# A change to a kernel

A Trainium2 kernel in raw Bass. Each change is traced through the code before it is run; then its result is given, and at the end why.

## The inputs

From the reference program:

~~~python
kernel_name = 'mk_decoder_preln_d1_seqx_r4_e64f81'
~~~

The reference program's inputs, by name, type and shape:

~~~text
x: float32 [8, 256, 512]
ctx_2048: float32 [8, 256, 512]
L0_attn_Wq: float32 [512, 512]
L0_attn_Wk: float32 [512, 128]
L0_attn_Wv: float32 [512, 128]
L0_attn_Wo: float32 [512, 512]
L0_xattn_ssm_kernel: float32 [32, 512]
L0_xattn_D: float32 [32]
L0_ffn_w_gate: float32 [2048, 512]
L0_ffn_w_up: float32 [2048, 512]
L0_ffn_w_down: float32 [512, 2048]
L0_ffn_subln_weight: float32 [2048]
~~~

## The kernel

This version passes the check below. Parts that the changes do not touch are left out, as marked.

~~~python
from contextlib import ExitStack
import concourse.bass as bass
from concourse import mybir
ALU = mybir.AluOpType
ACT = mybir.ActivationFunctionType
AX = mybir.AxisListType
BF16 = mybir.dt.bfloat16
F32 = mybir.dt.float32
F32R = mybir.dt.float32r
I32 = mybir.dt.int32
P = 128
B, T, C = 8, 256, 512
TT = T // P
CK = C // P
HKV, G, DH = 4, 4, 32
HQ = HKV * G
NV = TT * HKV
H2, HD = 32, 8
L = C
LB = L // P
PAIRS = HD * (HD + 1) // 2
WIDE = 64
CW = HD + HD // 2
SHIFTS = 3
EW = CW
KROW = 640
FF = 2048
NT = B * TT
WCH = 12
PIECES = WCH * FF // C
LN_EPS, RMS_EPS, SUB_EPS, Q_EPS = 1e-5, 1.1920929e-07, 1e-6, 1e-5
RSQRT_GUESS = float(0x5F3759DF)
MAGIC = 12582912.0
class Signal:
    def __init__(self, sem, per):
        self.sem, self.per = sem, per
    def at(self, turn, n):
        return turn * self.per + n
def wait(eng, signal, turn, n):
    eng.wait_ge(signal.sem, signal.at(turn, n))
def apart(eng):
    eng.nop(nofuse=True)
def some(n):
    return not isinstance(n, int) or n > 0
def spread(ap, n):
    return ap[:, :, None].broadcast_to([ap.shape[0], ap.shape[1], n])
def attention(nc, ctx, m, x, ctxt, wq, wv, wo, ssm, dskip, wall, krows):
    def sb(name, shape, dt=F32):
        return ctx.enter_context(nc.sbuf_tensor(name, shape, dt))
    def sig(name, per=1):
        return Signal(ctx.enter_context(nc.semaphore(name)), per)
    NH = NV + TT * HQ
# ... lines 53 to 75 left out
    SB, MB, OB, TB = m.ps[:, 0:2, :], m.ps[:, 2:4, :], m.ps[:, 4:6, :], m.ps[:, 6:8, :]
# ... lines 77 to 93 left out
    def score(n):
        return n // 4, n // 2 % 2, n % 2
    block = ctx.enter_context(nc.Block())
    @block.sync
    def _(sp):
        def spread_q(i):
            wait(sp, s_qhi, i, 2)
            wait(sp, s_qlo, i, 2)
            for kv in range(HKV):
                for row in range(4):
                    sp.dma_start(qx[row * DH:(row + 1) * DH, kv, :], qpart[row % 2][kv * DH:(kv + 1) * DH, :]
                                 ).then_inc(d_qx[kv].sem, 16)
# ... lines 106 to 123 left out
        spread_q(1)
        with sp.Fori(2, B - 1) as i:
            spread_q(i)
            for r in range(2):
# ... lines 128 to 141 left out
    def _(pe):
        def x_transpose(i, t):
            wait(pe, s_xn, i, t + 1)
            for k in range(CK):
                mm = pe.transpose(TB[:, t, k * P:(k + 1) * P], xn[:, t, k * P:(k + 1) * P], m.ident[:])
            mm.then_inc(s_xt.sem, 1)
        def v(i, t):
            wait(pe, s_xte, i, t + 1)
            for k in range(CK):
                mm = pe.matmul(TB[:, 0, t * P:(t + 1) * P], xt[:, k, t * P:(t + 1) * P], wv_s[:, k, :],
                               start=(k == 0), stop=(k == CK - 1))
            if t == TT - 1:
                mm.then_inc(s_v.sem, 1)
        def q(i, t, k, bank=MB):
            mm = pe.matmul(bank[:, t, :], xt[:, k, t * P:(t + 1) * P], wq_s[:, k, :],
                           start=(k == 0), stop=(k == CK - 1))
            if k == CK - 1:
                mm.then_inc(s_q.sem, 1)
        def qk_transpose(i, after=True):
            wait(pe, s_klo, i, 1)
            for t in range(TT):
                wait(pe, s_qn, i, t + 1)
                if after:
                    wait(pe, s_q2e, i - 2, t + 1)
                for k in range(CK):
# ... lines 167 to 174 left out
        def scores(i, n):
            kv, s, gp = score(n)
            if n % 4 == 0:
                wait(pe, d_qx[kv], i, 4 * 16)
            if n % 8 == 0:
                wait(pe, s_kx, i, n // 8 + 1)
            if n >= 2:
                wait(pe, s_e, i, n - 1)
            pe.matmul(SB[:, n % 2, :], kx[:, kv, s * P:(s + 1) * P].bitcast(F32R),
                      qx[:, kv, gp * C:(gp + 1) * C].bitcast(F32R), start=True, stop=True).then_inc(s_sc.sem, 1)
        def q2_transpose(i, t, has_next=True):
            wait(pe, s_xn2, i, t + 1)
            if has_next:
                wait(pe, s_klo, i + 2, 1)
            for k in range(CK):
                mm = pe.transpose(TB[:, t, k * P:(k + 1) * P], xn2[:, t, k * P:(k + 1) * P], m.ident[:])
            mm.then_inc(s_q2t.sem, 1)
# ... lines 192 to 200 left out
        def sum_values(i):
            wait(pe, s_vo, i, 1)
            for gp in range(2):
                for s in range(TT):
                    for kv in range(HKV):
                        mm = pe.matmul(OB[kv * DH:(kv + 1) * DH, gp, :], vo[:, s, kv * DH:(kv + 1) * DH],
                                       pt[:, s, kv, gp * C:(gp + 1) * C], start=(s == 0), stop=(s == TT - 1))
                mm.then_inc(s_pv.sem, 1)
        def project(i, first):
            if first:
                pe.wait_ge(d_wo.sem, 16)
            for t in range(TT):
# ... lines 213 to 217 left out
                mm.then_inc(s_wo.sem, 1)
        def turn(i, has_prev=True, has_next=True):
            makes_next = has_prev and has_next
            scores(i, 0)
            scores(i, 1)
            for t in range(TT):
                if makes_next:
                    x_transpose(i + 1, t)
                scores(i, 2 + t)
            for t in range(TT):
                if makes_next:
                    v(i + 1, t)
                scores(i, 4 + t)
            for n in range(TT * CK):
                if makes_next:
                    q(i + 1, n // CK, n % CK)
                scores(i, 6 + n)
            for t in range(TT):
                scores(i, 14 + t)
            sum_weights(i)
            for t in range(TT):
                if has_prev:
                    q2_transpose(i - 1, t, has_next)
            if not has_prev:
                wait(pe, s_qn, i + 1, 2)
            sum_values(i)
            if has_next:
                qk_transpose(i + 1, after=has_prev)
            else:
                pe.wait_ge(c_sum.sem, 1)
                pe.matmul(MB[:, 0, 0:3], m.ones[:], wsum[:], start=True, stop=True).then_inc(c_tot.sem, 1)
            project(i, not has_prev)
        pe.wait_ge(c_ident.sem, 2)
# ... lines 251 to 262 left out
        for k in range(CK):
            q(1, 0, k, bank=OB)
        qk_transpose(0, after=False)
        for k in range(CK):
            q(1, 1, k, bank=OB)
        wait(pe, s_qlo, 0, 2)
        for t in range(TT):
            v(1, t)
        turn(0, has_prev=False)
        with pe.Fori(1, B - 2) as i:
            turn(i)
        turn(B - 2)
# ... lines 275 to 283 left out
    def _(act):
        def x_out(i, t):
            wait(act, s_xt, i, t + 1)
            act.copy(xt[:, :, t * P:(t + 1) * P], TB[:, t, :].rearrange("p (k t) -> p k t", k=CK)
                     ).then_inc(s_xte.sem, 1)
        def v_out(i, first=False):
# ... lines 290 to 297 left out
            act.copy(vn.rearrange("p t n -> p (t n)"), v).then_inc(s_vn.sem, 1)
        def q_square(i, t, bank=MB):
            wait(act, s_q, i, t + 1)
            act.activation(sq[:, TT * P + t * C:TT * P + (t + 1) * C], bank[:, t, :], ACT.Square
                           ).then_inc(s_sq.sem, 1)
        def qk_out(i):
# ... lines 304 to 311 left out
        def exponential(i, n):
            kv, s, gp = score(n)
            if n == 0:
                wait(act, s_ks, i, 1)
            wait(act, s_sc, i, n + 1)
            c = s * HKV + kv
            act.activation(pt[:, s, kv, gp * C:(gp + 1) * C], SB[:, n % 2, :],
                           ACT.Exp, scale=kscale[:, c:c + 1]).then_inc(s_e.sem, 1)
        def q2_out(i, t):
            wait(act, s_q2t, i, t + 1)
            act.copy(m.qo.rearrange("p l b n -> p l (b n)")[:, :, bass.ds(i * T + t * P, P)],
                     TB[:, t, :].rearrange("p (k t) -> p k t", k=CK)).then_inc(s_q2e.sem, 1)
        def project(i, has_prev):
            for t in range(TT):
                wait(act, s_wo, i, t + 1)
                if t == 0 and has_prev:
                    wait(act, s_sso, i - 1, 2)
                elif t == 1:
                    wait(act, s_sso, i, 1)
                act.activation(osq[:], OB[:, t, :], ACT.Square, accum_out=sso[:, t:t + 1]
                               ).then_inc(s_sso.sem, 1)
        def weight_sums(i):
            for r in range(2):
                act.wait_ge(d_ws[r].sem, i * 16)
                act.activation(wst[:, r, :], wst[:, r, :], ACT.Abs,
                               accum_out=m.wabs[:, bass.ds((i - 1) * 2 + r, 1)]).then_inc(s_abs.sem, 1)
        def turn(i, has_prev=True, has_next=True):
            makes_next = has_prev and has_next
            exponential(i, 0)
            exponential(i, 1)
            for t in range(TT):
                if makes_next:
                    x_out(i + 1, t)
                exponential(i, 2 + t)
            exponential(i, 4)
            if makes_next:
                v_out(i + 1)
            for n in range(5, 10):
                exponential(i, n)
            if makes_next:
                q_square(i + 1, 0)
            for n in range(10, 13):
                exponential(i, n)
            if makes_next:
                q_square(i + 1, 1)
            for n in range(13, 16):
                exponential(i, n)
            for t in range(TT):
                if has_prev:
                    q2_out(i - 1, t)
            if has_next:
                if has_prev:
                    weight_sums(i)
                qk_out(i + 1)
            project(i, has_prev)
        for t in range(TT):
            x_out(0, t)
        v_out(0, first=True)
        for t in range(TT):
            q_square(0, t)
# ... lines 372 to 376 left out
        for t in range(TT):
            q_square(1, t, bank=OB)
        turn(0, has_prev=False)
        with act.Fori(1, B - 2) as i:
            turn(i)
        turn(B - 2)
# ... lines 383 to 386 left out
    def _(dve):
        def row(i, t):
            return m.x[:, bass.ds(t * B + i, 1), :].rearrange("p o c -> p (o c)")
# ... lines 390 to 399 left out
        def rows_in(i, first=False):
            layer_norm_stats(i, stats, mv, ve1, s_bn1, s_mv1, s_ve1)
            wait(dve, s_rs1, i, 1)
            for t in range(TT):
                if not first:
                    wait(dve, s_xt, i - 1, t + 1)
                nc.vector.tensor_scalar(xn[:, t, :], row(i, t), mv[:, t, 0:1], rs1[:, t:t + 1],
                                        ALU.subtract, ALU.mult).then_inc(s_xn.sem, 1)
        def k_low(i):
            wait(dve, s_khi, i, 1)
            wait(dve, s_vn, i, 1)
            nc.vector.tensor_tensor(kparts[:, :, 1, :, :].bitcast(F32R),
                                    TB[:, 0, 0:TT * P].rearrange("p (n d) -> p n d", d=DH)[:, :, None, :]
                                    .broadcast_to([P, NV, 2, DH]),
                                    kparts[:, :, 0, :, :], ALU.subtract).then_inc(s_klo.sem, 1)
        def qk_norms(i):
            for part, (lo, hi) in enumerate(((0, NV + HQ), (NV + HQ, NH))):
                wait(dve, s_sq, i, part + 2)
                nc.vector.tensor_reduce(ssq[:, lo:hi], sq[:, lo * DH:hi * DH].rearrange("p (n d) -> p n d", d=DH),
                                        AX.X, ALU.add).then_inc(s_ssq.sem, 1)
            wait(dve, s_ssq, i, 2)
            nc.vector.tensor_scalar(ve2[:], ssq[:], 1.0 / DH, RMS_EPS, ALU.mult, ALU.add).then_inc(s_ve2.sem, 1)
# ... lines 422 to 427 left out
            for k in range(3):
# ... lines 429 to 433 left out
                nc.vector.scalar_tensor_tensor(rqk[:], nt[:], 1.5, rqk[:], ALU.add, ALU.mult).then_inc(s_nr.sem, 1)
        def q_normalise(i, bank=MB):
            wait(dve, s_nr, i, 11)
            for t in range(TT):
                nc.vector.tensor_tensor(qn[:, t, :].rearrange("p (h d) -> p h d", d=DH),
                                        bank[:, t, :].rearrange("p (h d) -> p h d", d=DH),
                                        spread(rqk[:, NV + t * HQ:NV + (t + 1) * HQ], DH), ALU.mult
                                        ).then_inc(s_qn.sem, 1)
        def k_scales(i, first=False):
            if not first:
                wait(dve, s_e, i - 1, 16)
            nc.vector.tensor_scalar(kscale[:], rqk[:, 0:NV], 1.0, None, ALU.mult).then_inc(s_ks.sem, 1)
        def q_low(i):
            for t in range(TT):
                low, high = (qp.rearrange("p (g t) -> p g t", g=G)[:, :, t * P:(t + 1) * P]
                             for qp in (qpart[1], qpart[0]))
                wait(dve, s_qhi, i, t + 1)
                nc.vector.tensor_tensor(low.bitcast(F32R), TB[:, t, :].rearrange("p (k t) -> p k t", k=CK), high,
                                        ALU.subtract).then_inc(s_qlo.sem, 1)
        y = yt.rearrange("p g t -> p (g t)")
        def invert_sums(i, gp):
            wait(dve, s_den, i, gp + 1)
            nc.vector.reciprocal(y[:, gp * C:(gp + 1) * C], SB[:, gp, :]).then_inc(s_rd.sem, 1)
        def outputs(i, gp):
            wait(dve, s_pv, i, gp + 1)
            wait(dve, s_rd, i, gp + 1)
            nc.vector.tensor_tensor(y[:, gp * C:(gp + 1) * C], OB[:, gp, :], y[:, gp * C:(gp + 1) * C], ALU.mult
                                    ).then_inc(s_y.sem, 1)
# ... lines 462 to 474 left out
        def weight_sums():
            dve.wait_ge(s_abs.sem, WCH)
            nc.vector.tensor_reduce(wsum[:], m.wabs.rearrange("p (w k) -> p w k", w=3), AX.X, ALU.add
                                    ).then_inc(c_sum.sem, 1)
        def weight_means():
            dve.wait_ge(c_tot.sem, 1)
            nc.vector.tensor_scalar(m.wmean[:], MB[:, 0, 0:3], 1.0 / (FF * C), Q_EPS, ALU.mult, ALU.max
                                    ).then_inc(c_mean.sem, 1)
            dve.wait_ge(c_mean.sem, 1)
            nc.vector.reciprocal(wrec[:], m.wmean[:]).then_inc(c_scale.sem, 1)
            dve.wait_ge(c_scale.sem, 1)
            nc.vector.tensor_copy(m.wscale.rearrange("p (w k) -> p w k", w=3), spread(wrec[:], PIECES // 3))
        def turn(i, has_prev=True, has_next=True, rows=True):
            if has_next:
                k_low(i + 1)
                if rows:
                    rows_in(i + 2)
                qk_norms(i + 1)
                if not has_prev:
                    q_normalise(i + 1, bank=OB)
            else:
                weight_sums()
            invert_sums(i, 0)
            if has_next:
                if has_prev:
                    q_normalise(i + 1)
                k_scales(i + 1)
            outputs(i, 0)
            invert_sums(i, 1)
            outputs(i, 1)
            if has_next:
                q_low(i + 1)
            else:
                weight_means()
            residual(i)
# ... lines 510 to 515 left out
        dve.wait_ge(d_x0.sem, 16)
        rows_in(0, first=True)
        k_low(0)
        dve.wait_ge(d_x1.sem, 16)
        rows_in(1)
        qk_norms(0)
        q_normalise(0)
        k_scales(0, first=True)
        q_low(0)
        dve.wait_ge(d_x.sem, TT * 16)
        dve.wait_ge(d_k.sem, 32)
        nc.vector.tensor_tensor(kp[:, P - 1:P], kp[:, P - 1:P], dk[:], ALU.add).then_inc(c_kp.sem, 1)
        turn(0, has_prev=False)
        with dve.Fori(1, B - 2) as i:
            turn(i)
        turn(B - 2, rows=False)
        turn(B - 1, has_next=False)
    @block.gpsimd
    def _(pool):
        def power(out, var, signal_in, signal_out, i):
            wait(pool, signal_in, i, 1)
            nc.gpsimd.tensor_tensor(out[:], var[:], half[:], ALU.pow).then_inc(signal_out.sem, 1)
        def values(i, first=False):
            wait(pool, s_vn, i, 1)
            if not first:
                wait(pool, s_pv, i - 1, 2)
            apart(pool)
            nc.gpsimd.tensor_copy(vo[:], vn[:]).then_inc(s_vo.sem, 1)
        def turn(i, has_next=True, rows=True):
            if rows:
                power(rs1, ve1, s_ve1, s_rs1, i + 2)
            if has_next:
                values(i + 1)
            power(ro, ve3, s_ve3, s_ro, i)
            power(rs4, ve4, s_ve4, s_rs4, i)
# ... lines 551 to 555 left out
        power(rs1, ve1, s_ve1, s_rs1, 0)
        values(0, first=True)
        power(rs1, ve1, s_ve1, s_rs1, 1)
        turn(0)
        with pool.Fori(1, B - 2) as i:
            turn(i)
        turn(B - 2, rows=False)
# ... lines 563 to 567 left out
def load_toeplitz(eng, m, krows, h, r):
    eng.dma_start(m.toep[r][:], bass.AP(krows.tensor, h * KROW, [[1, P], [1, L]])).then_inc(m.d_toep[r].sem, 16)
def load_context(eng, m, ctxt, h, r):
    eng.dma_start(m.ctx[r].rearrange("p n d -> p (n d)"), ctxt[bass.ds(h, 1)].rearrange("o p n -> (o p) n")
                  ).then_inc(m.d_ctx[r].sem, 16)
def window(t, at, *dims):
    return bass.AP(t.tensor, t.offset + at, [t.ap[0], *[list(d) for d in dims]])
def context_products(nc, m, r, first):
    c, kv = m.ctx[r][:], m.kv[r].rearrange("p l (b s) -> p (l b) s", s=PAIRS)
    n = HD // 2 - first
    whole = nc.gpsimd.tensor_tensor(window(kv, first, (PAIRS, LB * B), (1, n), (HD // 2, HD)),
                                    window(c, 0, (CW, LB * B), (0, n), (1, HD)),
                                    window(c, first, (CW, LB * B), (1, n), (1, HD)), ALU.mult)
    if first == 0:
        whole.then_inc(m.s_sq.sem, 1)
    return nc.gpsimd.tensor_tensor(kv[:, :, HD * HD // 2:PAIRS], c[:, :, 0:HD // 2], c[:, :, HD // 2:HD], ALU.mult)
def convolutions(pe, m, r):
    for lb in range(LB):
        for d in range(lb + 1):
            mm = pe.matmul(m.ps[:, LB * r + lb, :].rearrange("p (b s) -> p b s", s=WIDE)[:, :, 0:PAIRS],
                           m.toep[r][:, d * P:(d + 1) * P],
                           m.kv[r][:, lb - d, :].rearrange("p (b s) -> p b s", s=PAIRS),
                           start=(d == 0), stop=(d == lb))
    return mm
def convolve(nc, ctx, m, ctxt, wall, krows):
    def sb(name, shape, dt=F32):
        return ctx.enter_context(nc.sbuf_tensor(name, shape, dt))
    def sig(name, per=1):
        return Signal(ctx.enter_context(nc.semaphore(name)), per)
    NB = LB * B
    wst = m.wst
    wt = m.wt.rearrange("p a (b n) -> p (a b) n", n=C)
    qo = m.qo.rearrange("p l b n -> p (l b) n")
    ys = [sb(f"ys{r}", [P, NB, SHIFTS, EW]) for r in range(2)]
# ... lines 602 to 608 left out
    PR, H = H2 // 2, HD // 2
    def sums(r):
        return m.ps[:, LB * r:LB * (r + 1), :].rearrange("p l (b s) -> p (l b) s", s=WIDE)
# ... lines 612 to 621 left out
    def add_up(dve, h, r):
        dve.wait_ge(s_z1.sem, h + 1)
        dve.wait_ge(s_z2.sem, h + 1)
        apart(dve)
        nc.vector.tensor_reduce(qo[:, :, bass.ds(h * HD, HD)], z[r][:], AX.X, ALU.add).then_inc(s_red.sem, 1)
    def sync(sp):
        def toeplitz(i, r):
            sp.wait_ge(m.s_conv.sem, 2 * i + r - 1)
            load_toeplitz(sp, m, krows, 2 * i + r, r)
        def context(i, r):
            sp.wait_ge(m.s_kv.sem, 2 * i + r - 1)
            sp.wait_ge(s_sq.sem, 2 * i + r - 1)
            load_context(sp, m, ctxt, 2 * i + r, r)
        def weights(i, s, first=False):
            if not first:
                sp.wait_ge(s_tern.sem, 3 * i + s - 2)
            sp.dma_start(wst[:, s, :], wall[bass.ds(3 * i + s, 1)].rearrange("o p n -> (o p) n")
                         ).then_inc(d_wc[s].sem, 16)
        for s in range(3):
            weights(0, s, first=True)
        with sp.Fori(1, PR - 1) as i:
            toeplitz(i, 0)
            context(i + 1, 0)
# ... lines 645 to 653 left out
    def gpsimd(pool):
# ... lines 655 to 663 left out
        def turn(i, r, first=False):
            h = 2 * i + r
            pool.wait_ge(m.s_conv.sem, h - 1)
            pool.wait_ge(m.d_ctx[r].sem, 16 * (i + 1))
            context_products(nc, m, r, 1).then_inc(m.s_kv.sem, 1)
            multiply_shifted(h - 2, r, first)
        for r in range(2):
            turn(1, r, first=True)
        with pool.Fori(2, PR) as i:
            for r in range(2):
                turn(i, r)
        for r in range(2):
            multiply_shifted(H2 - 2 + r, r)
    def tensor(pe):
        def conv(h, r, heads_loaded):
            pe.wait_ge(m.d_toep[r].sem, heads_loaded * 16)
            pe.wait_ge(m.s_kv.sem, h + 1)
            pe.wait_ge(s_sq.sem, h + 1)
            convolutions(pe, m, r).then_inc(m.s_conv.sem, 1)
        conv(1, 1, 1)
        with pe.Fori(1, PR) as i:
            for r in range(2):
                pe.wait_ge(s_z1.sem, 2 * i + r - 1)
                conv(2 * i + r, r, i + 1)
    def scalar(act):
        def empty(h, r, first=False):
            act.wait_ge(m.s_conv.sem, h + 1)
            if not first:
                act.wait_ge(s_z2.sem, h - 1)
            y = sums(r)[:, :, 0:H * HD].rearrange("p n (i d) -> p n d i", d=H)[:, :, 1:H, :]
            act.copy(ys[r][:, :, :, SHIFTS:SHIFTS + HD], y)
            act.copy(ys[r][:, :, :, 0:SHIFTS], y[:, :, :, HD - SHIFTS:HD]).then_inc(s_ys.sem, 1)
        def squares(h, r, loads):
            act.wait_ge(m.d_ctx[r].sem, loads * 16)
            act.activation(window(m.kv[r].rearrange("p l n -> p (l n)"), 0, (PAIRS, NB), (H, HD)),
                           m.ctx[r][:, :, 0:HD], ACT.Square).then_inc(s_sq.sem, 1)
        def double(h, r, first=False):
            if not first:
                act.wait_ge(s_z1.sem, h - 1)
                act.wait_ge(s_z2.sem, h - 1)
            act.copy(qd[r][:], qo[:, :, bass.ds(h * HD, HD)][:, :, None, :].broadcast_to([P, NB, 2, HD])
                     ).then_inc(s_qd.sem, 1)
        def ternary(i, s):
            n = 3 * i + s
            act.wait_ge(d_wc[s].sem, (i + 1) * 16)
            apart(act)
            act.activation(wst[:, s, :], wst[:, s, :], ACT.Identity, bias=m.magic[:, 0:1],
                           scale=m.wscale[:, bass.ds(n, 1)]).then_inc(s_rnd.sem, 1)
            act.wait_ge(s_rnd.sem, n + 1)
            apart(act)
            act.activation(wt[:, bass.ds(n, 1), :].rearrange("p o n -> p (o n)"),
                           wst[:, s, :], ACT.Sign, bias=m.magic[:, 1:2]).then_inc(s_tern.sem, 1)
        def turn(i, first=False):
            for r in range(2):
                empty(2 * i + r, r, first)
                squares(2 * i + r + 2, r, i + 2)
                ternary(i, 2 * r)
                double(2 * i + r + 2, r)
                if r == 0:
                    ternary(i, 1)
        for r in range(2):
            double(r, r, first=True)
        turn(0, first=True)
        with act.Fori(1, PR - 1) as i:
            turn(i)
        for r in range(2):
            empty(H2 - 2 + r, r)
        for s in range(3):
            ternary(PR - 1, s)
    def vector(dve):
        multiply(dve, 0, 0)
        multiply(dve, 1, 1)
        add_up(dve, 0, 0)
        with dve.Fori(1, PR - 1) as i:
            for r in range(2):
                dve.wait_ge(s_red.sem, 2 * i + r - 1)
                multiply(dve, 2 * i + r, r)
                add_up(dve, 2 * i + r - 1, 1 - r)
    return sync, tensor, scalar, vector, gpsimd, multiply, add_up
def ffn(nc, ctx, m, g, out, multiply, add_up):
    def sb(name, shape, dt=F32):
        return ctx.enter_context(nc.sbuf_tensor(name, shape, dt))
    def two(name, shape, dt=F32):
        return [sb(f"{name}{r}", shape, dt) for r in range(2)]
    def sig(name, per=1):
        return Signal(ctx.enter_context(nc.semaphore("f_" + name)), per)
    IC = FF // C
    FK = FF // P
    gate_w, up_w = m.wt[:, 0:4, :], m.wt[:, 4:8, :]
    down_w = m.wt[:, 8:12, :].rearrange("p a (b n) -> p (a b) n", n=C)
    qo = m.qo.rearrange("p l b n -> p l (b n)")
    toep, kv0, kv1 = m.toep, m.kv[0].rearrange("p l n -> p (l n)"), m.kv[1].rearrange("p l n -> p (l n)")
    ys = [y.rearrange("p n d e -> p (n d e)") for y in m.ys]
    gb = m.wst.rearrange("p a n -> p (a n)")
    identb = sb("identb", [P, P], BF16)
    half, w3 = sb("fhalf", [P, 1]), sb("w3", [P, 1])
    conv_part = sb("conv_part", [P, LB, P])
    st, mv, ve, rs = sb("st", [P, 6]), sb("mv3", [P, 2]), sb("ve", [P, 1]), sb("rs", [P, 1])
    xq32, xq = sb("xq32", [P, C])[:], two("xq", [P, C], BF16)
    mx, cl, rc, s127, cx, cx2 = (sb(n, [P, 1]) for n in ("mx", "cl", "rc", "s127", "cx", "cx2"))
    cf_all = sb("cf_all", [P, NT])
    xqt = two("xqt", [P, CK, P], BF16)
    rl, r2 = ([kv[:, r * C:(r + 1) * C] for r in range(2)] for kv in (kv0, kv1))
    a = [t[:] for t in toep]
    asq, ss = sb("asq", [P, C]), sb("ss", [P, IC])
    act_w = [m.big[:, 0:FF], m.big[:, FF:2 * FF]]
    act32 = m.big[:, 2 * FF:3 * FF]
    act8 = [y.bitcast(BF16)[:, 0:FF] for y in ys]
    act8t = two("act8t", [P, FK, P], BF16)
    mb4 = sb("mb4", [P, IC])
    cc, sm, var, r4, cr, mb, bm, rb, qs = (sb(n, [P, 1]) for n in (
        "cc", "sm", "var", "r4", "cr", "mb", "bm", "rb", "qs"))
    fd = two("fd", [P, 1])
    ot = two("ot", [P, C])
    GB, UB, TB, DB = m.ps[:, 0:2, :], m.ps[:, 2:4, :], m.ps[:, 4, :], m.ps[:, 7, :]
    xn = m.ps[:, 5, :]
    tbb = TB.bitcast(BF16)
    first_banks, first_rows = [GB[:, 0, :], GB[:, 1, :]], UB[:, 0, :].bitcast(BF16)
    d_g, c_ident, c_half, c_w3 = (sig(n) for n in ("g_in", "ident", "half", "w3"))
    s_turned, s_x2, s_bn, s_mv, s_ve, s_rs, s_xn = (sig(n) for n in (
        "turned", "x2", "bn", "mv", "ve", "rs", "xn"))
    s_mx, s_cl, s_rc, s_s127, s_cx, s_cx2, s_cf = (sig(n) for n in ("mx", "cl", "rc", "s127", "cx", "cx2", "cf"))
    s_x32, s_xq, s_xqt, s_xqe = (sig(n) for n in ("x32", "xq", "xqt", "xqe"))
    s_g, s_u, s_rl, s_r2, s_a, s_as, s_w, s_mb4 = (sig(n, IC) for n in ("g", "u", "rl", "r2", "a", "as", "w", "mb4"))
    s_sm, s_cc, s_var, s_r4, s_mb, s_cr, s_bm, s_rb, s_qs, s_fd = (sig(n) for n in (
        "sm", "cc", "var", "r4", "mb", "cr", "bm", "rb", "qs", "fd"))
    s_a32, s_a8, s_dn, s_fin = (sig(n) for n in ("a32", "a8", "dn", "fin"))
    d_a8t, d_xqt = ([sig(f"d_{n}{r}") for r in range(2)] for n in ("a8t", "xqt"))
    d_place = sig("d_place", 16)
    d_o = [sig("d_o0"), sig("d_o1")]
    outv = out.rearrange("b (t p) c -> (b t) p c", p=P)
    def schedule(turn, fori):
        turn(0, 0, after=False, last=False)
        turn(1, 1, last=False)
        turn(2, 0, pair=1, final_first=False)
        turn(3, 1, pair=1)
        turn(4, 0, pair=2)
        turn(5, 1, pair=2, stores=1)
        with fori(3, NT // 2 - 1) as i:
            for r in range(2):
                turn(2 * i + r, r, pair=i, stores=i - 2 + r)
        turn(NT - 2, 0, pair=NT // 2 - 1, stores=NT // 2 - 3, rows=False)
        turn(NT - 1, 1, pair=NT // 2 - 1, stores=NT // 2 - 2, rows=False, more=False)
    def sync(sp):
        def place(t, half=0):
            sp.dma_start(conv_part[:], qo[:, :, bass.ds(t * T - half * (B * T - P), P)]).then_inc(d_place.sem, 16)
        def place_next(t, half=0):
            wait(sp, s_turned, t - 1, 1)
            place(t, half)
        def store(t, r, half=0):
            wait(sp, s_fin, t, 1)
            sp.dma_start(outv[bass.ds(t * TT - half * (NT - 1), 1)].rearrange("o p c -> (o p) c"), ot[r][:]
                         ).then_inc(d_o[r].sem, 16)
        def turn_act(t, r):
            wait(sp, s_a8, t, 1)
            apart(sp)
            sp.dma_start(act8t[r][:], act8[r], transpose=True).then_inc(d_a8t[r].sem, 16)
        def turn_rows(t, r, first=False):
            if not first:
                wait(sp, s_u, t - 2, IC)
                apart(sp)
            wait(sp, s_xq, t, 1)
            apart(sp)
            sp.dma_start(xqt[r][:], xq[r][:], transpose=True).then_inc(d_xqt[r].sem, 16)
        sp.wait_ge(m.s_red.sem, H2 // 2)
        place(2)
        sp.wait_ge(m.s_tern.sem, PIECES)
        sp.dma_start(gb[:], g.rearrange("(o n) -> o n", o=1).broadcast_to([P, FF])).then_inc(d_g.sem, 16)
        place_next(3)
        turn_rows(1, 1, first=True)
        place_next(4)
        turn_rows(2, 0)
        place_next(5)
        turn_act(0, 0)
        turn_rows(3, 1)
        for t in range(3, 5):
            place_next(t + 3)
            turn_act(t - 2, t % 2)
            turn_rows(t + 1, (t + 1) % 2)
            store(t - 3, (t + 1) % 2)
        sp.wait_ge(m.s_red.sem, H2)
        place_next(B, 1)
        turn_act(3, 1)
        turn_rows(6, 0)
        store(2, 0)
        with sp.Fori(3, 5) as i:
            for r in range(2):
                place_next(2 * i + r + 3, 1)
                turn_act(2 * i + r - 2, r)
                turn_rows(2 * i + r + 1, 1 - r)
                store(2 * i + r - 3, 1 - r)
        place_next(13, 1)
        turn_act(8, 0)
        turn_rows(11, 1)
        store(7, 1)
        for t in range(11, NT - 1):
            if t + 3 < NT:
                place_next(t + 3, 1)
            turn_act(t - 2, t % 2)
            turn_rows(t + 1, (t + 1) % 2)
            store(t - 3, (t + 1) % 2, 1)
        for t in range(NT - 3, NT):
            turn_act(t, t % 2)
            store(t - 1, (t - 1) % 2, 1)
        store(NT - 1, 1, 1)
        for r in range(2):
            sp.wait_ge(d_o[r].sem, 16 * NT // 2)
    def tensor(pe):
        def turn_conv_part(t, part=conv_part, bank=TB):
            if part is conv_part:
                wait(pe, d_place, t - 2, 16)
                wait(pe, s_x2, t - 1, 1)
            for k in range(LB):
                mm = pe.transpose(bank[:, k * P:(k + 1) * P], part[:, k, :], m.ident[:])
            mm.then_inc(s_turned.sem, 1)
        def turn_first_rows():
            wait(pe, s_xq, 0, 1)
            for k in range(CK):
                mm = pe.transpose(first_rows[:, k * P:(k + 1) * P], xq[0][:, k * P:(k + 1) * P], identb[:])
            mm.then_inc(s_xqt.sem, 1)
        def down(t, r, turned, first=False):
            pe.wait_ge(d_a8t[r].sem, turned * 16)
            if first:
                pe.wait_ge(m.s_tern.sem, PIECES)
            else:
                wait(pe, s_fin, t - 1, 1)
            for k in range(FK):
                mm = pe.matmul(DB, act8t[r][:, k, :], down_w[:, k, :], start=(k == 0), stop=(k == FK - 1))
            mm.then_inc(s_dn.sem, 1)
        def turn(t, r, after=True, last=True, rows=True, more=True, pair=0, stores=0, final_first=True):
            if after:
                pe.wait_ge(d_xqt[r].sem, (pair + r) * 16)
            else:
                wait(pe, s_xqe, t, 1)
            for n in range(IC):
                if n >= 2:
                    wait(pe, s_a, t, n - 1)
                elif after:
                    wait(pe, s_a, t - 1, n + 3)
                for bank, wt, s in ((GB, gate_w, s_g), (UB, up_w, s_u)):
                    for k in range(CK):
                        mm = pe.matmul(bank[:, n % 2, :], xqt[r][:, k, :], wt[:, k, n * C:(n + 1) * C],
                                       start=(k == 0), stop=(k == CK - 1))
                    mm.then_inc(s.sem, 1)
                if n == 0 and rows:
                    turn_conv_part(t + 2)
            if last:
                down(t - 2, r, pair, first=not final_first)
        pe.wait_ge(m.s_red.sem, H2 // 2)
        pe.wait_ge(m.s_z1.sem, H2 - 1)
        for t in range(2):
            turn_conv_part(t, qo[:, :, t * T:t * T + P], first_banks[t])
        pe.wait_ge(c_ident.sem, 2)
        turn_first_rows()
        pe.wait_ge(m.s_tern.sem, PIECES * 2 // 3)
        schedule(turn, pe.Fori)
        for t in (NT - 2, NT - 1):
            down(t, t % 2, NT // 2)
    def scalar(act):
        def relu(t, n):
            wait(act, s_g, t, n + 1)
            act.activation(rl[n % 2][:], GB[:, n % 2, :], ACT.Relu).then_inc(s_rl.sem, 1)
            wait(act, s_rl, t, n + 1)
            act.activation(r2[n % 2][:], rl[n % 2][:], ACT.Square).then_inc(s_r2.sem, 1)
        def square(t, n, after=True):
            wait(act, s_a, t, n + 1)
            if n >= 1:
                wait(act, s_as, t, n)
            elif after:
                wait(act, s_as, t - 1, IC)
                wait(act, s_sm, t - 1, 1)
            act.activation(asq[:], a[n % 2][:], ACT.Square, accum_out=ss[:, n:n + 1]).then_inc(s_as.sem, 1)
        def first_rows_out():
            wait(act, s_xqt, 0, 1)
            act.copy(xqt[0].rearrange("p k t -> p (k t)"), first_rows[:, 0:C]).then_inc(s_xqe.sem, 1)
        def rows_scaled(t):
            wait(act, s_s127, t, 1)
            wait(act, s_xq, t - 1, 1)
            act.activation(xq32, xn, ACT.Identity, bias=m.magic[:, 0:1], scale=s127[:]).then_inc(s_x32.sem, 1)
        def quantise(t, r):
            wait(act, s_qs, t, 1)
            act.activation(act32, act_w[r], ACT.Identity, bias=m.magic[:, 0:1], scale=qs[:]).then_inc(s_a32.sem, 1)
        def turn(t, r, after=True, last=True, rows=True, more=True, pair=0, stores=0, final_first=True):
            relu(t, 0)
            if after:
                square(t - 1, 3)
            relu(t, 1)
            if more:
                rows_scaled(t + 1)
            relu(t, 2)
            square(t, 0, after)
            square(t, 1)
            relu(t, 3)
            if after:
                quantise(t - 1, 1 - r)
            square(t, 2)
        first_rows_out()
        schedule(turn, act.Fori)
        square(NT - 1, 3)
        quantise(NT - 1, 1)
    def vector(dve):
        def row(t):
            return m.x[:, bass.ds(t, 1), :].rearrange("p o c -> p (o c)")
        def rows_x2(t, bank=TB):
            wait(dve, s_turned, t, 1)
            nc.vector.tensor_tensor(row(t), bank, row(t), ALU.add).then_inc(s_x2.sem, 1)
        def rows_stats(t):
            wait(dve, s_x2, t, 1)
            apart(dve)
            nc.vector.bn_stats(st[:], row(t)).then_inc(s_bn.sem, 1)
        def rows_mean(t):
            wait(dve, s_bn, t, 1)
            apart(dve)
            nc.vector.bn_aggr(mv[:], st[:]).then_inc(s_mv.sem, 1)
        def rows_var(t):
            wait(dve, s_mv, t, 1)
            nc.vector.tensor_scalar(ve[:], mv[:, 1:2], LN_EPS, None, ALU.add).then_inc(s_ve.sem, 1)
        def rows_norm(t, first=False):
            wait(dve, s_rs, t, 1)
            if not first:
                wait(dve, s_x32, t - 1, 1)
            nc.vector.tensor_scalar(xn, row(t), mv[:, 0:1], rs[:], ALU.subtract, ALU.mult).then_inc(s_xn.sem, 1)
        def rows_greatest(t):
            wait(dve, s_xn, t, 1)
            nc.vector.tensor_reduce(mx[:], xn, AX.X, ALU.max, apply_absolute_value=True).then_inc(s_mx.sem, 1)
        def rows_scale(t):
            wait(dve, s_mx, t, 1)
            nc.vector.tensor_scalar(cl[:], mx[:], Q_EPS, None, ALU.max).then_inc(s_cl.sem, 1)
            wait(dve, s_cl, t, 1)
            nc.vector.reciprocal(rc[:], cl[:]).then_inc(s_rc.sem, 1)
            nc.vector.tensor_scalar(cx[:], cl[:], 1.0 / 127.0, None, ALU.mult).then_inc(s_cx.sem, 1)
            wait(dve, s_rc, t, 1)
            nc.vector.tensor_scalar(s127[:], rc[:], 127.0, None, ALU.mult).then_inc(s_s127.sem, 1)
            wait(dve, s_cx, t, 1)
            nc.vector.tensor_scalar(cx2[:], cx[:], cx[:], w3[:], ALU.mult, ALU.mult).then_inc(s_cx2.sem, 1)
            wait(dve, s_cx2, t, 1)
            nc.vector.tensor_scalar(cf_all[:, bass.ds(t, 1)], cx2[:], cx[:], None, ALU.mult).then_inc(s_cf.sem, 1)
        def first_rows_int():
            wait(dve, s_s127, 0, 1)
            nc.vector.tensor_scalar(xq32, xn, s127[:], MAGIC, ALU.mult, ALU.add).then_inc(s_x32.sem, 1)
            wait(dve, s_x32, 0, 1)
            nc.vector.tensor_scalar(xq[0][:], xq32, -MAGIC, None, ALU.add).then_inc(s_xq.sem, 1)
        def chunk(t, n, after=True):
            wait(dve, s_r2, t, n + 1)
            wait(dve, s_u, t, n + 1)
            if n >= 2 or after:
                tp, np_ = (t, n - 1) if n >= 2 else (t - 1, n - 1 + IC)
                wait(dve, s_as, tp, np_)
                wait(dve, s_w, tp, np_)
            nc.vector.tensor_tensor(a[n % 2][:], UB[:, n % 2, :], r2[n % 2][:], ALU.mult).then_inc(s_a.sem, 1)
        def greatest(t, n, r):
            wait(dve, s_w, t, n + 1)
            nc.vector.tensor_reduce(mb4[:, n:n + 1], act_w[r][:, n * C:(n + 1) * C], AX.X, ALU.max,
                                    apply_absolute_value=True).then_inc(s_mb4.sem, 1)
        def scale(t, r):
            cf = cf_all[:, bass.ds(t, 1)]
            wait(dve, s_as, t, IC)
            nc.vector.tensor_reduce(sm[:], ss[:], AX.X, ALU.add).then_inc(s_sm.sem, 1)
            nc.vector.tensor_scalar(cc[:], cf, cf, 1.0 / FF, ALU.mult, ALU.mult).then_inc(s_cc.sem, 1)
            wait(dve, s_cc, t, 1)
            wait(dve, s_sm, t, 1)
            nc.vector.tensor_scalar(var[:], sm[:], cc[:], SUB_EPS, ALU.mult, ALU.add).then_inc(s_var.sem, 1)
            wait(dve, s_mb4, t, IC)
            nc.vector.tensor_reduce(mb[:], mb4[:], AX.X, ALU.max).then_inc(s_mb.sem, 1)
        def scale_b(t, r):
            cf = cf_all[:, bass.ds(t, 1)]
            wait(dve, s_r4, t, 1)
            nc.vector.tensor_scalar(cr[:], r4[:], cf, None, ALU.mult).then_inc(s_cr.sem, 1)
            wait(dve, s_mb, t, 1)
            wait(dve, s_cr, t, 1)
            nc.vector.tensor_scalar(bm[:], mb[:], cr[:], Q_EPS, ALU.mult, ALU.max).then_inc(s_bm.sem, 1)
            wait(dve, s_bm, t, 1)
            nc.vector.reciprocal(rb[:], bm[:]).then_inc(s_rb.sem, 1)
            wait(dve, s_rb, t, 1)
            nc.vector.tensor_scalar(qs[:], rb[:], cr[:], 127.0, ALU.mult, ALU.mult).then_inc(s_qs.sem, 1)
            nc.vector.tensor_scalar(fd[r][:], bm[:], m.wmean[:, 2:3], 1.0 / 127.0, ALU.mult, ALU.mult
                                    ).then_inc(s_fd.sem, 1)
        def final(t, r, stores):
            wait(dve, s_dn, t, 1)
            wait(dve, s_fd, t, 1)
            if some(stores):
                dve.wait_ge(d_o[r].sem, stores * 16)
            nc.vector.scalar_tensor_tensor(ot[r][:], DB, fd[r][:], row(t), ALU.mult, ALU.add).then_inc(s_fin.sem, 1)
        def turn(t, r, after=True, last=True, rows=True, more=True, pair=0, stores=0, final_first=True):
            chunk(t, 0, after)
            if last and final_first:
                final(t - 3, 1 - r, stores)
            if not after:
                rows_norm(t + 1)
                rows_greatest(t + 1)
                rows_scale(t + 1)
            if rows:
                rows_x2(t + 2)
            if after:
                greatest(t - 1, 3, 1 - r)
            if rows:
                rows_stats(t + 2)
            chunk(t, 1, after)
            if after:
                scale(t - 1, 1 - r)
            if rows:
                rows_mean(t + 2)
                rows_var(t + 2)
            if after:
                wait(dve, s_mb, t - 1, 1)
            greatest(t, 0, r)
            if after:
                scale_b(t - 1, 1 - r)
            chunk(t, 2)
            greatest(t, 1, r)
            if rows:
                rows_norm(t + 2)
            chunk(t, 3)
            if rows:
                rows_greatest(t + 2)
                rows_scale(t + 2)
            greatest(t, 2, r)
        nc.vector.memset(half[:], -0.5).then_inc(c_half.sem, 1)
        nc.vector.tensor_scalar(w3[:], m.wmean[:, 0:1], m.wmean[:, 0:1], m.wmean[:, 1:2], ALU.mult, ALU.mult
                                ).then_inc(c_w3.sem, 1)
        dve.wait_ge(c_w3.sem, 1)
        odd, even = H2 - 1, H2 - 2
        dve.wait_ge(m.s_red.sem, even - 1)
        multiply(dve, even, 0)
        add_up(dve, even - 1, 1)
        rows_x2(0, first_banks[0])
        rows_stats(0)
        dve.wait_ge(m.s_red.sem, odd - 1)
        multiply(dve, odd, 1)
        rows_mean(0)
        rows_var(0)
        add_up(dve, even, 0)
        rows_norm(0, first=True)
        rows_greatest(0)
        rows_scale(0)
        first_rows_int()
        rows_x2(1, first_banks[1])
        rows_stats(1)
        add_up(dve, odd, 1)
        rows_mean(1)
        rows_var(1)
        schedule(turn, dve.Fori)
        greatest(NT - 1, 3, 1)
        scale(NT - 1, 1)
        final(NT - 3, 1, NT // 2 - 2)
        scale_b(NT - 1, 1)
        for t in (NT - 2, NT - 1):
            final(t, t % 2, NT // 2 - 1)
    def gpsimd(pool):
        def power(out, var, ready, done, t):
            wait(pool, ready, t, 1)
            nc.gpsimd.tensor_tensor(out[:], var[:], half[:], ALU.pow).then_inc(done.sem, 1)
        def weigh(t, n, r):
            wait(pool, s_a, t, n + 1)
            nc.gpsimd.tensor_tensor(act_w[r][:, n * C:(n + 1) * C], a[n % 2][:], gb[:, n * C:(n + 1) * C], ALU.mult
                                    ).then_inc(s_w.sem, 1)
        def integers(t, r, after=True):
            wait(pool, s_a32, t, 1)
            if after:
                wait(pool, s_dn, t - 2, 1)
            apart(pool)
            nc.gpsimd.tensor_scalar(act8[r][:], act32, 1.0, -MAGIC, ALU.mult, ALU.add).then_inc(s_a8.sem, 1)
        def rows_integers(t, r, stored):
            wait(pool, s_x32, t, 1)
            if some(stored):
                pool.wait_ge(d_xqt[r].sem, stored * 16)
            apart(pool)
            nc.gpsimd.tensor_scalar(xq[r][:], xq32, 1.0, -MAGIC, ALU.mult, ALU.add).then_inc(s_xq.sem, 1)
        def turn(t, r, after=True, last=True, rows=True, more=True, pair=0, stores=0, final_first=True):
            weigh(t, 0, r)
            weigh(t, 1, r)
            if after:
                power(r4, var, s_var, s_r4, t - 1)
            if more:
                rows_integers(t + 1, 1 - r, pair)
            if rows:
                power(rs, ve, s_ve, s_rs, t + 2)
            weigh(t, 2, r)
            weigh(t, 3, r)
            if after:
                integers(t - 1, 1 - r, after=last and final_first)
        nc.gpsimd.memset(identb[:], 0.0).then_inc(c_ident.sem, 1)
        pool.wait_ge(c_ident.sem, 1)
        nc.gpsimd.affine_select(out=identb[:], in_=identb[:], compare_op=ALU.not_equal, fill=1.0, base=0,
                                pattern=[[-1, P]], channel_multiplier=1).then_inc(c_ident.sem, 1)
        pool.wait_ge(c_half.sem, 1)
        power(rs, ve, s_ve, s_rs, 0)
        power(rs, ve, s_ve, s_rs, 1)
        pool.wait_ge(d_g.sem, 16)
        schedule(turn, pool.Fori)
        power(r4, var, s_var, s_r4, NT - 1)
        integers(NT - 1, 1)
    return sync, tensor, scalar, vector, gpsimd
class Memory:
    pass
def decoder_layer(nc, x, ctxt, wq, wv, wo, ssm, dskip, wall, g, out):
    krows = nc.dram_tensor("krows", (H2, KROW), F32, kind="Internal").ap()
    with ExitStack() as ctx:
        def sb(name, shape, dt=F32):
            return ctx.enter_context(nc.sbuf_tensor(name, shape, dt))
        m = Memory()
        m.x = sb("x_all", [P, NT, C])
        m.qo = sb("qo", [P, LB, B, T])
        m.big = sb("big", [P, 8192])[:]
        m.ident, m.ones = sb("ident", [P, P]), sb("ones", [P, P])
        m.magic = sb("magic", [P, 2])
        m.wabs, m.wscale, m.wmean = sb("wabs", [P, WCH]), sb("wscale", [P, PIECES]), sb("wmean", [P, 3])
        m.ps = ctx.enter_context(nc.psum_tensor("ps", [P, 8, 512], F32))
        m.toep = [sb(f"toep{r}", [P, L]) for r in range(2)]
        m.kv = [sb(f"kv{r}", [P, LB, B * PAIRS]) for r in range(2)]
        m.ctx = [sb(f"ctx{r}", [P, LB * B, CW]) for r in range(2)]
        m.d_ctx = [Signal(ctx.enter_context(nc.semaphore(f"d_ctx{r}")), 16) for r in range(2)]
        m.d_toep = [Signal(ctx.enter_context(nc.semaphore(f"d_toep{r}")), 16) for r in range(2)]
        m.s_kv, m.s_sq, m.s_conv = (Signal(ctx.enter_context(nc.semaphore(n)), 1) for n in ("s_kv", "s_csq", "s_conv"))
        with ExitStack() as stage:
            m.wst = stage.enter_context(nc.sbuf_tensor("wst", [P, 2, FF], F32))
            attention(nc, stage, m, x, ctxt, wq, wv, wo, ssm, dskip, wall, krows)
        m.wt = sb("wt", [P, WCH, FF], BF16)
        m.wst = sb("wst2", [P, 4, C])
        conv_sync, conv_tensor, conv_scalar, conv_vector, conv_gpsimd, multiply, add_up = convolve(
            nc, ctx, m, ctxt, wall, krows)
        ffn_sync, ffn_tensor, ffn_scalar, ffn_vector, ffn_gpsimd = ffn(nc, ctx, m, g, out, multiply, add_up)
        block = ctx.enter_context(nc.Block())
        @block.sync
        def _(sp):
            conv_sync(sp)
            ffn_sync(sp)
        @block.tensor
        def _(pe):
            conv_tensor(pe)
            ffn_tensor(pe)
        @block.scalar
        def _(act):
            conv_scalar(act)
            ffn_scalar(act)
        @block.vector
        def _(dve):
            conv_vector(dve)
            ffn_vector(dve)
        @block.gpsimd
        def _(pool):
            conv_gpsimd(pool)
            ffn_gpsimd(pool)
def kernel(**inputs):
    import numpy as np
    import concourse.bacc as bacc
    from concourse.bass_utils import run_bass_kernel_spmd
    f = {k: np.ascontiguousarray(v) for k, v in inputs.items()}
    wq = f["L0_attn_Wq"].reshape(C, HKV, G, DH).transpose(0, 2, 1, 3).reshape(C, C)
    wo = f["L0_attn_Wo"].reshape(HKV, G, DH, C).transpose(1, 0, 2, 3).reshape(C, C)
    ctxt = f["ctx_2048"].transpose(2, 0, 1).reshape(LB, P, B, T)[:, ::-1].transpose(1, 0, 2, 3)
    ctxt = ctxt.reshape(P, LB * B, H2, HD).transpose(2, 0, 1, 3)
    ctxt = np.concatenate([ctxt, ctxt[..., 0:CW - HD]], -1).reshape(H2, P, LB * B * CW)
    wall = np.concatenate([
        f["L0_ffn_w_gate"].T.reshape(4, P, FF), f["L0_ffn_w_up"].T.reshape(4, P, FF),
        f["L0_ffn_w_down"].T.reshape(4, 4, P, C).transpose(0, 2, 1, 3).reshape(4, P, FF)])
    wall = wall.reshape(WCH, P, FF // C, C).transpose(0, 2, 1, 3).reshape(PIECES, P, C)
    arrays = {"x": f["x"], "ctxt": ctxt, "wq": wq, "wv": f["L0_attn_Wv"], "wo": wo,
              "ssm": f["L0_xattn_ssm_kernel"], "dskip": f["L0_xattn_D"], "wall": wall,
              "g": f["L0_ffn_subln_weight"]}
    arrays = {k: np.ascontiguousarray(v) for k, v in arrays.items()}
    nc = bacc.Bacc("TRN2", target_bir_lowering=False, num_devices=1)
    aps = [nc.dram_tensor(f"in_{k}", v.shape, mybir.dt.from_np(v.dtype), kind="ExternalInput").ap()
           for k, v in arrays.items()]
    out = nc.dram_tensor("out_y", (B, T, C), F32, kind="ExternalOutput").ap()
# ... lines 1229 to 1232 left out
~~~

## The check

Each version is built for the chip and then run in the instruction-level simulator with its race detector on. The run must end, and the outputs must be finite and agree with the reference within bounds. A version can fail by a data race, a semaphore race, a deadlock, NaN or inf, wrong values, a read of memory that it has not written, or a refusal by the build. The simulator fills memory that was never written with NaN and refuses most reads of bytes that still belong to an earlier tile. The race detector takes semaphore waits and drains, with what follows from them, as order. Queue order serves between TensorE's matmuls and transposes, except in the row-tile case below; on another engine it does not order a compute instruction's write after an earlier compute instruction's read, whatever the distance. It also counts as data races, when nothing orders them, two engines on one PSUM bank and 32-partition quadrant, reads included; two matmuls from different row tiles of one tiling mode into one bank and quadrant; and two Pool instructions in which different Q7 cores both read or both write the same 16 partitions, the cores being counted from each operand's start partition. A wait on an engine's compute instruction covers its earlier compute instructions. Most reads of SBUF or PSUM bytes last written under another tensor's name are refused, padding included.

## Change 1, to the kernel above

~~~diff
--- before.py
+++ after.py
@@ -770,7 +770,6 @@
     act32 = m.big[:, 2 * FF:3 * FF]
     act8 = [y.bitcast(BF16)[:, 0:FF] for y in ys]
     act8t = two("act8t", [P, FK, P], BF16)
-    mb4 = sb("mb4", [P, IC])
     cc, sm, var, r4, cr, mb, bm, rb, qs = (sb(n, [P, 1]) for n in (
         "cc", "sm", "var", "r4", "cr", "mb", "bm", "rb", "qs"))
     fd = two("fd", [P, 1])
@@ -784,7 +783,7 @@
         "turned", "x2", "bn", "mv", "ve", "rs", "xn"))
     s_mx, s_cl, s_rc, s_s127, s_cx, s_cx2, s_cf = (sig(n) for n in ("mx", "cl", "rc", "s127", "cx", "cx2", "cf"))
     s_x32, s_xq, s_xqt, s_xqe = (sig(n) for n in ("x32", "xq", "xqt", "xqe"))
-    s_g, s_u, s_rl, s_r2, s_a, s_as, s_w, s_mb4 = (sig(n, IC) for n in ("g", "u", "rl", "r2", "a", "as", "w", "mb4"))
+    s_g, s_u, s_rl, s_r2, s_a, s_as, s_w = (sig(n, IC) for n in ("g", "u", "rl", "r2", "a", "as", "w"))
     s_sm, s_cc, s_var, s_r4, s_mb, s_cr, s_bm, s_rb, s_qs, s_fd = (sig(n) for n in (
         "sm", "cc", "var", "r4", "mb", "cr", "bm", "rb", "qs", "fd"))
     s_a32, s_a8, s_dn, s_fin = (sig(n) for n in ("a32", "a8", "dn", "fin"))
@@ -896,11 +895,11 @@
             else:
                 wait(pe, s_xqe, t, 1)
             for n in range(IC):
-                if n >= 2:
-                    wait(pe, s_a, t, n - 1)
-                elif after:
-                    wait(pe, s_a, t - 1, n + 3)
-                for bank, wt, s in ((GB, gate_w, s_g), (UB, up_w, s_u)):
+                for bank, wt, s, free in ((GB, gate_w, s_g, s_rl), (UB, up_w, s_u, s_a)):
+                    if n >= 2:
+                        wait(pe, free, t, n - 1)
+                    elif after:
+                        wait(pe, free, t - 1, n + 3)
                     for k in range(CK):
                         mm = pe.matmul(bank[:, n % 2, :], xqt[r][:, k, :], wt[:, k, n * C:(n + 1) * C],
                                        start=(k == 0), stop=(k == CK - 1))
@@ -1011,10 +1010,9 @@
                 wait(dve, s_as, tp, np_)
                 wait(dve, s_w, tp, np_)
             nc.vector.tensor_tensor(a[n % 2][:], UB[:, n % 2, :], r2[n % 2][:], ALU.mult).then_inc(s_a.sem, 1)
-        def greatest(t, n, r):
-            wait(dve, s_w, t, n + 1)
-            nc.vector.tensor_reduce(mb4[:, n:n + 1], act_w[r][:, n * C:(n + 1) * C], AX.X, ALU.max,
-                                    apply_absolute_value=True).then_inc(s_mb4.sem, 1)
+        def greatest(t, r):
+            wait(dve, s_w, t, IC)
+            nc.vector.tensor_reduce(mb[:], act_w[r], AX.X, ALU.max, apply_absolute_value=True).then_inc(s_mb.sem, 1)
         def scale(t, r):
             cf = cf_all[:, bass.ds(t, 1)]
             wait(dve, s_as, t, IC)
@@ -1023,8 +1021,6 @@
             wait(dve, s_cc, t, 1)
             wait(dve, s_sm, t, 1)
             nc.vector.tensor_scalar(var[:], sm[:], cc[:], SUB_EPS, ALU.mult, ALU.add).then_inc(s_var.sem, 1)
-            wait(dve, s_mb4, t, IC)
-            nc.vector.tensor_reduce(mb[:], mb4[:], AX.X, ALU.max).then_inc(s_mb.sem, 1)
         def scale_b(t, r):
             cf = cf_all[:, bass.ds(t, 1)]
             wait(dve, s_r4, t, 1)
@@ -1054,30 +1050,24 @@
                 rows_scale(t + 1)
             if rows:
                 rows_x2(t + 2)
-            if after:
-                greatest(t - 1, 3, 1 - r)
+            chunk(t, 1, after)
             if rows:
                 rows_stats(t + 2)
-            chunk(t, 1, after)
             if after:
                 scale(t - 1, 1 - r)
             if rows:
                 rows_mean(t + 2)
                 rows_var(t + 2)
             if after:
-                wait(dve, s_mb, t - 1, 1)
-            greatest(t, 0, r)
-            if after:
+                greatest(t - 1, 1 - r)
                 scale_b(t - 1, 1 - r)
             chunk(t, 2)
-            greatest(t, 1, r)
             if rows:
                 rows_norm(t + 2)
             chunk(t, 3)
             if rows:
                 rows_greatest(t + 2)
                 rows_scale(t + 2)
-            greatest(t, 2, r)
         nc.vector.memset(half[:], -0.5).then_inc(c_half.sem, 1)
         nc.vector.tensor_scalar(w3[:], m.wmean[:, 0:1], m.wmean[:, 0:1], m.wmean[:, 1:2], ALU.mult, ALU.mult
                                 ).then_inc(c_w3.sem, 1)
@@ -1103,7 +1093,7 @@
         rows_mean(1)
         rows_var(1)
         schedule(turn, dve.Fori)
-        greatest(NT - 1, 3, 1)
+        greatest(NT - 1, 1)
         scale(NT - 1, 1)
         final(NT - 3, 1, NT // 2 - 2)
         scale_b(NT - 1, 1)
@@ -1139,9 +1129,9 @@
             if rows:
                 power(rs, ve, s_ve, s_rs, t + 2)
             weigh(t, 2, r)
-            weigh(t, 3, r)
             if after:
                 integers(t - 1, 1 - r, after=last and final_first)
+            weigh(t, 3, r)
         nc.gpsimd.memset(identb[:], 0.0).then_inc(c_ident.sem, 1)
         pool.wait_ge(c_ident.sem, 1)
         nc.gpsimd.affine_select(out=identb[:], in_=identb[:], compare_op=ALU.not_equal, fill=1.0, base=0,
~~~

### Trace

1. The diff, in order.
 - `mb4` (16 bytes a partition) and the semaphore `s_mb4` are removed.
 - PE `turn`: the `GB` matmul (banks 0, 1) now waits on `s_rl`; the `UB` matmul (banks 2, 3) keeps `s_a`, and each wait sits directly before its own bank's group.
 - DVE `greatest(t, r)`: one reduction over the 2048 columns of `act_w[r]` into `mb`, incrementing `s_mb`. `scale` loses the old `mb` reduction.
 - DVE `turn`: `chunk(t, 1)` moves before `rows_stats`; one `greatest(t - 1)` sits before `scale_b(t - 1)`.
 - The DVE tail calls `greatest(NT - 1, 1)` once.
 - Pool `turn`: `integers(t - 1)` moves before `weigh(t, 3)`.

2. `greatest`. Its input is `act_w[r] = m.big[...]`, [128, 2048] fp32 in SBUF; its output is [128, 1]. An X-axis reduction on DVE is legal there. `wait(dve, s_w, t, IC)` covers all four `weigh` writes. `s_mb` has `per` 1 and now gets its single increment per t here, so `wait(dve, s_mb, t, 1)` in `scale_b` still counts correctly. Could `mb` be overwritten while the previous `bm` instruction reads it? `scale_b(t-1)` waits on `s_bm` after that read, which precedes the next `greatest`. Closed.

3. The read of `act_w` is later than before: is it ordered before `weigh(t+1, 0)` rewrites that slot? `greatest(t-1)` is in DVE turn t; `weigh(t+1, 0)` waits for `s_a` of `chunk(t+1, 0)`, a later DVE instruction, and that wait covers earlier ones. ACT's read in `quantise(t-1)` is covered by Pool's wait for `s_a32` in `integers(t-1)`, still in turn t.

4. Pool move: can it deadlock? In turn t, `integers(t-1)` needs `quantise(t-1)`, behind `relu(t, 3)` and `square(t, 1)` on ACT. Those need chunks 0 and 1, and `s_g` for n = 3; PE reaches that after `UB` n = 2, which needs only chunk 0. `quantise` also needs `scale_b(t-1)`, which needs `power(r4)` (earlier on Pool) and `greatest(t-1)`, satisfied by `weigh(t-1, 3)` of the preceding turn. Nothing there needs `weigh(t, 3)`. Its `s_dn` wait for t-3 is met by `down` in PE turn t-1. At t = 1 and 2, `after` is False and no `s_dn` wait exists. No cycle.

5. `chunk(t, 1)` moved earlier: `a[1]` was read by `square(t-1, 3)` and `weigh(t-1, 3)`. Its waits are `s_as` and `s_w` at (t-1, 4), covering both. ACT issues `square(t-1, 3)` before `relu(t, 1)`, so the chain runs forward. `scale(t-1)` keeps its waits on `s_as`, `s_cc` and `s_sm`.

6. PE `GB` wait, bank side. Bank n % 2 is read by the `Relu` of n-2. For n = 2, `wait(pe, s_rl, t, 1)` covers `relu(t, 0)`; for n = 0, `s_rl` at (t-1, 3) covers `relu(t-1, 2)`. No PSUM conflict on banks 0 and 1. `UB` keeps its chunk waits.

7. What else hung on the old `s_a` wait? Formerly `s_g` for n implied that chunk n-2 had finished, and that chunk also reads SBUF: `nc.vector.tensor_tensor(a[n % 2][:], UB[:, n % 2, :], r2[n % 2][:], ...)`. ACT writes the same buffer in `act.activation(r2[n % 2][:], rl[n % 2][:], ACT.Square)`. Its only waits are `s_g` before the Relu and `s_rl` before the Square. Is every rewrite of `r2` after its reader?
 - `relu(t, 0)` against chunk (t-1, 2): `square(t-1, 2)` earlier on ACT waits `s_a` (t-1, 3). Ordered.
 - `relu(t, 1)` against chunk (t-1, 3): `square(t-1, 3)` comes before it and waits `s_a` (t-1, 4). Ordered.
 - `relu(t, 3)` against chunk (t, 1): `square(t, 1)` comes first and waits `s_a` (t, 2). Ordered.
 - `relu(t, 2)` against chunk (t, 0): `square(t, 0)`, with the needed `s_a` (t, 1), comes after it. Open.

8. Does another path order that last pair? At t = 0, `rows_scaled(1)` waits `s_s127` for row 1, and DVE runs `rows_scale(1)` after `chunk(0, 0)` because `after` is False. Ordered there.
 At t = 1, `after` is True. `rows_scaled(2)` waits for `rows_scale(2)`, run at the end of DVE turn 0, and for `s_xq` of row 1, from Pool turn 0. Neither covers `chunk(1, 0)`.
 Through PE, `GB` n = 2 waits `s_rl` (1, 1), which is ACT's own Relu. The earlier PE instructions waited `s_a` (0, 3) and (0, 4), and `turn_conv_part(3)` waited `s_x2` of row 2, from DVE turn 0. The `s_a` (1, 1) wait now stands after `GB` n = 2, before `UB` n = 2, so `s_g` (1, 3) does not include it.
 A middle turn such as t = 8 has the same waits one turn behind; at t = 15 `rows_scaled` is absent and nothing replaces it.

9. So `r2[0]`, columns 0 to 511 of `kv1`, is read by DVE in `chunk(1, 0)` and rewritten by ACT in the Square of `relu(1, 2)`, with no semaphore path between. The engines are independent processors synchronised only by semaphores, as the Trainium skill's architecture overview says; a chunk that usually finishes first does not supply order.

10. Is `rl` exposed too? The Square of n-2 reads `rl[n % 2]`; `relu(t, n-1)` waits on its own Relu, issued after that Square, so the wait covers it. Closed. Shifting later tensors by `mb4`'s removal touches no transpose buffer, as `xqt` and `act8t` are allocated before it. The left-out `multiply` and `multiply_shifted` lines decide nothing here.

11. Weighing: counts, the Pool move and the new reduction all hold. The missing order on `r2[0]` exists on every schedule from t = 1, and no deadlock, build fault or unwritten read precedes it. The forecast is a data race report between ACT's Square write and DVE's chunk read.

Verdict before the run: it fails with a data race (chance of passing: 5 in 100).

### Result

The version failed with a data race.

~~~text
RaceCondition: Single-core race (core 0)
WRITE(kv1) without proper synchronization with prior op READ(kv1) which is DVE instruction #480, but this WRITE is only synchronized with DVE instructions through #477.
Prior Instruction I-3550 : DVE TensorTensor wait:S[f_w]>=3 out=[dt.float32@toep0_set:[[512, 128], [1, 512]]] in=[dt.float32@ps_set+1024:[[4096, 128], [1, 512]], dt.float32@kv1_set:[[1152, 128], [1, 512]]] op=AluOpType.mult  update:S[f_a]++1
Current Instruction I-3031 : ACT Activation wait:S[f_rl]>=7 out=[dt.float32@kv1_set:[[1152, 128], [1, 512]]] in=[dt.float32@kv0_set:[[1152, 128], [1, 512]], 0, 1, 0] func=ActivationFunctionType.Square  update:S[f_r2]++1
~~~

## Trying a fix

Steps 7 to 9 found this: `f_rl>=7` marks the Square of `relu(1, 2)`, and DVE #480, waiting `f_w>=3`, is `chunk(1, 0)`, both on `kv1`. The Square needs `s_a` at (t, n - 1); waiting there leaves the earlier `GB` release intact.

~~~diff
--- before.py
+++ after.py
@@ -923,4 +923,6 @@
             wait(act, s_g, t, n + 1)
             act.activation(rl[n % 2][:], GB[:, n % 2, :], ACT.Relu).then_inc(s_rl.sem, 1)
+            if n >= 2:
+                wait(act, s_a, t, n - 1)
             wait(act, s_rl, t, n + 1)
             act.activation(r2[n % 2][:], rl[n % 2][:], ACT.Square).then_inc(s_r2.sem, 1)
~~~

For n = 2 the Square now follows `chunk(t, 0)`; at (1, 2) the wait is `s_a` >= 5. For n = 3 it repeats the order from `square(t, 1)`. The new risk is a deadlock, but `chunk(t, 0)` needs only `r2` of n = 0, `UB` n = 0 and the preceding turn's third square and weigh. All precede this wait. A second race hidden by the first remains possible; the other buffers appear ordered. Chance of passing: 90 in 100.

The patched version passed the check.

The run confirms that the added `s_a` wait before the Square removes the reported race and brings no deadlock in the simulator; the patched version was not run on a chip. It cures the fault. It gives up the Square of n = 2 running beside `chunk(t, 0)`; the early `GB` release stays. "needs only" lists that chunk's own waits: it also stands behind earlier DVE work, such as the preceding turn's `rows_scale`.

## Why change 1 failed

The rule is the stated check's: a write must be ordered after an earlier read on another engine. In the passing kernel PE waited for `chunk(t, 0)` before `GB` n = 2, so the `s_g` that `relu(t, 2)` awaited carried that order.

A chip is exposed too: the Trainium skill's architecture overview says the engines run in parallel, ordered only by semaphores. Whether values would actually go wrong there is not run.

The trace in hindsight. Steps 7 to 9 decided it: they isolate `r2[0]`, and the pair they name, `chunk(1, 0)` against the Square of `relu(1, 2)`, is the one reported. The result settles the open question of step 8: `rows_scaled(2)` gives too little order at t = 1. No deciding step rested on left-out lines.

To carry over. When a matmul's wait is swapped for an earlier signal that frees only its PSUM bank, list the SBUF buffers whose reuse by later consumers of that matmul's semaphore had relied on the old wait. Check each for another semaphore path, turn by turn.
